# A change to a kernel

A Trainium2 kernel in raw Bass. Each change is traced through the code before it is run; then its result is given, and at the end why.

## The inputs

From the reference program:

~~~python
kernel_name = 'mk_vit_tower_d1_tok_img256_r4_30f2f9'
~~~

The reference program's inputs, by name, type and shape:

~~~text
x: float32 [4, 64, 64, 64]
L0_tok_qkv_w: float32 [192, 64]
L0_tok_qkv_b: float32 [192]
L0_tok_proj_w: float32 [64, 64]
L0_tok_proj_b: float32 [64]
L0_attn_W_dbc: float32 [64, 48]
L0_attn_W_dt: float32 [16, 64]
L0_attn_b_dt: float32 [64]
L0_attn_A_log: float32 [64, 16]
L0_attn_D: float32 [64]
L0_ffn_router_w: float32 [32, 64]
L0_ffn_router_b: float32 [32]
L0_ffn_W1: float32 [32, 64, 16]
L0_ffn_b1: float32 [32, 16]
L0_ffn_W2: float32 [32, 16, 64]
L0_ffn_b2: float32 [32, 64]
~~~

## The kernel

This version passes the check below. Parts that the changes do not touch are left out, as marked.

~~~python
from contextlib import ExitStack
import concourse.bass as bass
from concourse import mybir
F32 = mybir.dt.float32
I32 = mybir.dt.int32
BF16 = mybir.dt.bfloat16
ALU = mybir.AluOpType
ACT = mybir.ActivationFunctionType
AX = mybir.AxisListType
P = 128
C = 64
NH, HD = 8, 8
SIDE = 64
L = SIDE * SIDE
BATCH = 4
HALVES = 2
SLOTS = BATCH * L // P
QUADS = SLOTS // 4
CHUNKS = 8
WIN = 64
NS = 16
RANK = 16
NE, HID = 32, 16
# ... lines 24 to 27 left out
TAIL = 64
BLK = 504
BLOCKS = (L - TAIL) // BLK
# ... lines 31 to 35 left out
K_SINC = K_COSC + 8
K_HEAD = K_SINC + 8
K_COSR = K_HEAD + 2
# ... lines 39 to 41 left out
K_EYE = K_SEG + 8 * TAIL
K_WIN = K_EYE + NE
K_END = K_WIN + 2
def vit_layer(nc, x, qkv_w, qkv_b, proj_w, proj_b, w_dbc, w_dt, b_dt, a_log, d_skip,
              router_w, router_b, w1, b1, w2, b2, consts, out):
    ctx = ExitStack()
    with ctx:
        def sb(name, shape, dt=F32):
            return ctx.enter_context(nc.sbuf_tensor(name, shape, dt))
        def sem(name):
            return ctx.enter_context(nc.semaphore(name))
        psum = ctx.enter_context(nc.psum_tensor("psum", [P, 8, 512], F32))
        banks = [psum[:, i, :] for i in range(8)]
        kc = sb("kc", [P, K_END])
        h_all = sb("h_all", [P, SLOTS, C])
        big_a = sb("big_a", [P, HALVES * L])
        big_bc = sb("big_bc", [P, 2, HALVES * L])
        big_b, big_c = big_bc[:, 0, :], big_bc[:, 1, :]
        u_all = sb("u_all", [P, HALVES * L])
        w_v = sb("w_v", [P, P])
# ... lines 62 to 64 left out
        b_col = sb("b_col", [P, 1])
        d_col = sb("d_col", [P, 1])
        a_neg = sb("a_neg", [P, NS])
        ident = kc[:, K_IDENT:K_IDENT + P]
        xT, qkT = big_a, big_bc
        xT_cols = u_all
# ... lines 71 to 76 stand in the diff
            w_qkv_t = sb1("w_qkv_t", [P, 3 * C])
            wdt = sb1("wdt", [RANK, C])
            wd_t = sb1("wd_t", [RANK, P])
            wraw = sb1("wraw", [P, 2, C])
            wraw2 = sb1("wraw2", [C, 2, C])
# ... lines 82 to 104 left out
            qk_done, qk_act, qk_dve = sem("qk_done"), sem("qk_act"), sem("qk_dve")
            xin = h_all[:, :, :]
            def copy_x(eng, op, n, *kind):
# ... lines 108 to 110 left out
                for arr, r_step, c_step in ((xT, 8, 1), (xT_cols, 1, 8)):
                    at = j * WIN + rho * r_step + c4 * 4 * c_step
                    a = arr[:, at:at + 1]
                    dst = bass.AP(tensor=a.tensor, offset=a.offset,
                                  ap=[list(a.ap[0]), [c_step, 4], [4 * WIN, 32], [2 * r_step, 4]])
                    i = op(dst, bank, *kind)
                return i
            def copy_qk(eng, m, eta):
                half, qk, v = m // 16, m // 8 % 2, m % 8
                q = slice(64 * eta, 64 * eta + 64)
                dst = qkT[q, qk, half * L:half * L + L].rearrange("p (s r c) -> p s r c", r=8, c=8)
                dst = dst[:, :, :, v] if eta else dst[:, :, v, :]
                eng.wait_ge(qk_done, m + 1)
                src = banks[4 + m % 4][q, :].rearrange("p (s c) -> p s c", c=8)
                return dst, src, rbias[q, qk, v:v + 1], SCALE if qk == 0 else 1.0
            with nc.Block() as block:
                @block.sync
                def _(sp):
                    sp.dma_start(kc[:, :], consts).then_inc(kc_in, 16)
                    rows = x.rearrange("b (a z) col d -> (b a) (z col) d", z=2)
                    for ch in range(CHUNKS):
                        for w in range(2):
                            sp.dma_start(xin[:, ch * 16 + w:ch * 16 + 16:2, :],
                                         rows[:, ch * 16 + w * 8:ch * 16 + w * 8 + 8, :]).then_inc(x_in[ch], 16)
                    dup(sp, wd, w_dbc, scan_in)
                    dup(sp, b_col, b_dt.rearrange("(d o) -> d o", o=1), scan_in)
# ... lines 137 to 142 stand in the diff
                        act.dma_start(wraw[:, d, :], qkv_w[0:2 * C, :]).then_inc(w_in, 16)
                        act.dma_start(wraw2[:, d, :], qkv_w[2 * C:3 * C, :]).then_inc(w_in, 16)
                        act.dma_start(praw[:, d, :], proj_w).then_inc(w_in, 16)
                    act.dma_start(w_ext[C:C + 1, :], proj_b.rearrange("(o d) -> o d", o=1)).then_inc(row_in, 16)
                    act.dma_start(bv_col[:, :], qkv_b[2 * C:3 * C].rearrange("(d o) -> d o", o=1)).then_inc(row_in, 16)
# ... lines 148 to 151 left out
                    for m in range(32):
                        dst, psum_in, bias, scale = copy_qk(act, m, m % 2)
                        act.activation(dst, psum_in, ACT.Identity, bias=bias, scale=scale).then_inc(qk_act, 1)
# ... lines 155 to 158 left out
                def _(pool):
# ... lines 160 to 162 left out
                    pool.memset(w_v[:, :], 0.0).then_inc(zeroed, 1)
# ... lines 164 to 168 left out
                    for qk in range(2):
                        for eta in range(2):
                            def part(src):
                                v = src[:, qk * C:qk * C + C].rearrange("p (h e d) -> p h e d", e=2, d=4)
                                return v[:, :, eta, :].unsqueeze(1).broadcast_to([P, 8, 8, 4])
                            def trig(at):
                                v = kc[:, at:at + 32].rearrange("p (v d) -> p v d", d=4)
                                return v.unsqueeze(2).broadcast_to([P, 8, 8, 4])
                            dst = [rtmp[:, i].rearrange("p v (h d) -> p v h d", d=4) for i in range(2)]
                            pool.tensor_tensor(dst[0], part(w_qkv_t), trig(K_COSR), ALU.mult).then_inc(rot_made, 1)
                            pool.tensor_tensor(dst[1], part(w_swap), trig(K_SINR), ALU.mult).then_inc(rot_made, 1)
                            done += 2
                            pool.wait_ge(rot_made, done)
                            for w in range(2):
                                q = slice(64 * w, 64 * w + 64)
                                a, b = (rtmp[q, k].rearrange("p v (g n) -> p v g n", g=4) for k in range(2))
                                i = pool.tensor_tensor(rot[q, qk, eta, :, :, w, :], a, b, ALU.add)
                                i.then_inc(rot_made, 1)
# ... lines 187 to 192 stand in the diff
                    pe.wait_ge(w_in, 16 * 6)
                    pe.transpose(banks[2][:, 0:P], wraw[:, :, :], ident)
                    pe.transpose(banks[2][:, P:P + C], wraw2[:, :, :], kc[0:C, 0:C])
                    pe.transpose(banks[2][:, P + C:2 * P], praw[:, :, :], kc[0:C, 0:C]).then_inc(wt_done, 1)
                    pe.wait_ge(bqk_in, 16 * 4)
                    pe.matmul(banks[3][:, 0:2], kc[0:C, K_PERM:K_PERM + P], b_raw[0:C, :], start=True, stop=True,
                              skip_group_check=True).then_inc(wt_done, 1)
                    pe.matmul(banks[1][:, 0:2], kc[C:P, K_PERM:K_PERM + P], b_raw[C:P, :], start=True, stop=True,
# ... lines 201 to 216 left out
                    for half in range(2):
# ... lines 218 to 221 left out
                        by_row, by_col = (arr[:, half * L:half * L + L].rearrange("p (b s v n) -> p s b v n", b=2, v=8, n=8)
                                          for arr in (xT, xT_cols))
                        for n in range(16):
                            qk, v = n // 8, n % 8
                            m = half * 16 + n
                            if m >= 4:
                                pe.wait_ge(qk_act, m - 3)
                                pe.wait_ge(qk_dve, m - 3)
# ... lines 230 to 238 left out
                def _(dve):
# ... lines 240 to 244 left out
                    for w in range(2):
                        q = slice(64 * w, 64 * w + 64)
                        dve.tensor_copy(w_v[q, :].rearrange("p (e w n d) -> p w e n d", e=2, w=2, n=4)[:, w],
# ... lines 248 to 257 left out
                    for qk in range(2):
                        dve.tensor_scalar(rb_t[:, :], kc[:, K_COSC:K_COSC + 8], bqk[:, qk:qk + 1],
                                          SCALE if qk == 0 else 1.0, ALU.mult, ALU.mult).then_inc(prep, 1)
                        dve.tensor_scalar(rbias[:, qk, :], kc[:, K_SINC:K_SINC + 8], bqk_swap[:, qk:qk + 1],
                                          SCALE if qk == 0 else 1.0, ALU.mult, ALU.mult).then_inc(prep, 1)
# ... lines 263 to 281 left out
                    dve.scalar_tensor_tensor(w_out[:, C:P], nmean[:, :].broadcast_to([P, C]), 1.0 / C, w_out[:, 0:C],
                                             ALU.mult, ALU.add).then_inc(mean_done, 1)
                    for m in range(32):
                        dst, psum_in, bias, scale = copy_qk(dve, m, 1 - m % 2)
                        dve.tensor_scalar(dst, psum_in, scale, bias, ALU.mult, ALU.add).then_inc(qk_dve, 1)
                        if m == 15:
                            dve.wait_ge(wdt_turned, 1)
                            dve.tensor_copy(wd_t[:, :], banks[0][0:RANK, 0:P]).then_inc(wdt_copied, 1)
                    dve.wait_ge(wd_done, 1)
                    dve.wait_ge(wd_zeroed, 1)
                    for b in range(2):
                        q = slice(64 * b, 64 * b + 64)
# ... lines 294 to 305 stand in the diff
    ident = kc[:, K_IDENT:K_IDENT + P]
    with ExitStack() as ctx:
        def sb(name, shape, dt=F32):
# ... lines 309 to 322 stand in the diff
        xc = sb("xc", [P, 2, 4, C])
        sq = sb("sq", [P, 4, C])
        ssum = sb("ssum", [P, 4])
        var = sb("var", [P, 4])
# ... lines 327 to 335 stand in the diff
        inv_done, o_done, proj_done = sem("inv_done"), sem("o_done"), sem("proj_done")
        o_turned, o_copied = sem("o_turned"), sem("o_copied")
        h_done, xc_done = sem("h_done"), sem("xc_done")
        sq_done, ssum_done, var_done = sem("sq_done"), sem("ssum_done"), sem("var_done")
        rstd_done, xh_done = sem("rstd_done"), sem("xh_done")
        u_turned, u_copied = sem("u_turned"), sem("u_copied")
        LAST = QUADS + 3
        def steps(eng, body):
            for i in range(-2, LAST + 1):
                body(i, i % 2)
        def live(i, lag):
            return 0 <= i - lag < QUADS
        def first(i, lag=0):
            return i - lag <= 0
# ... lines 350 to 392 stand in the diff
                        pool.tensor_tensor(rstd[:, :], var[:, :], mhalf[:, :], ALU.pow).then_inc(rstd_done, 1)
                        pool.wait_ge(rstd_done, i - 2)
                        if not first(i, 3):
                            pool.wait_ge(u_turned, i - 3)
                        pool.tensor_tensor(xh[:, :, :], xc[:, 1 - par, :, :],
                                           rstd[:, :].unsqueeze(2).broadcast_to([P, 4, C]), ALU.mult
                                           ).then_inc(xh_done, 1)
                    if live(i, 2):
                        pool.wait_ge(xc_done, i - 1)
                        if not first(i, 2):
# ... lines 403 to 410 stand in the diff
                pe.wait_ge(ones_set, 2)
                def scores(i):
                    pe.wait_ge(k_masked, i + 1)
                    pe.wait_ge(q_masked, i + 1)
                    if not first(i):
                        pe.wait_ge(low_done, i * 2)
                    for f in range(2):
                        for b in range(2):
                            for g in range(4):
                                q, at = slice(32 * g, 32 * g + 32), f * 256 + b * P
                                m = pe.matmul(banks[g][:, at:at + P], q_st[q, f, b, :], k_st[q, f, b, :, :],
                                              start=True, stop=True, skip_group_check=True)
                                if f == 1 and b == 1:
                                    m.then_inc(scores_done, 1)
                def turn(i, f):
# ... lines 426 to 428 left out
                    for half in range(2):
                        if not (first(i) and f == 0):
                            pe.wait_ge(prob_t_done, i * 4 + (2 * f + half - 1))
                        for n in range(4):
                            at = half * 8 + n * 2
                            m = pe.transpose(banks[4 + half][:, n * P:n * P + P], prob[:, f, at:at + 2, :], ident)
                        m.then_inc(turned, 1)
                def products(i, par, f):
                    pe.wait_ge(prob_t_done, i * 4 + (2 * f + 2))
                    if f == 0:
                        pe.wait_ge(v_copied, i * 2 + 2)
                        if not first(i):
# ... lines 441 to 443 left out
                    for b in range(2):
                        for n in range(4):
                            for w in range(2):
                                at = ((2 * f + b) * 4 + n) * 18
                                m = pe.matmul(banks[6][64 * w:64 * w + 64, at:at + 18],
                                              prob_t[:, f, n * 2 + b, 64 * w:64 * w + 64], v_st[:, par, 2 * f + b, w, n, :],
# ... lines 450 to 452 left out
                def turn_o(i):
                    pe.wait_ge(o_done, i + 1)
                    if not first(i):
# ... lines 456 to 469 left out
                def values(i):
                    pe.wait_ge(x_staged, i * 16 + 16)
                    if not first(i):
                        pe.wait_ge(prob_t_done, i * 4)
                    for s in range(4):
                        for e in range(2):
                            m = pe.matmul(banks[5][64 * e:64 * e + 64, s * 64:s * 64 + 64], x_st[:, s % 2, s // 2, :],
                                          w_v[:, e, :], start=True, stop=True, skip_group_check=True)
# ... lines 478 to 485 left out
                def body(i, par):
                    if live(i, -1):
                        scores(i + 1)
                    if live(i, 4):
                        turn_u(i - 4, i)
                    if live(i, 0):
                        turn(i, 1)
                    if live(i, 1):
                        turn_o(i - 1)
                    if live(i, 0):
                        products(i, par, 0)
                        products(i, par, 1)
                    if live(i, -1):
                        values(i + 1)
                    if live(i, 1):
                        project(i - 1)
                    if live(i, -1):
                        turn(i + 1, 0)
                steps(pe, body)
            @block.scalar
            def _(act):
# ... lines 507 to 509 left out
                def copy_t(i, f):
                    for half in range(2):
                        act.wait_ge(turned, i * 4 + (2 * f + half + 1))
                        if half == 0 and not first(i):
# ... lines 514 to 516 left out
                def copy_v(i, par):
                    act.wait_ge(v_done, i * 2 + 2)
                    if not first(i, 1):
                        act.wait_ge(pv_done, i * 4 - 4)
                    for e in range(2):
                        q = slice(64 * e, 64 * e + 64)
                        dst = v_st[q, par, :, :, :, 9 * e:9 * e + 8].rearrange("p s w n d -> p (s w n) d")
                        act.activation(dst, banks[5][q, 0:256].rearrange("p (s d) -> p s d", d=HD), ACT.Copy
                                       ).then_inc(v_copied, 1)
                def copy_o(i):
                    act.wait_ge(o_turned, i + 1)
                    if not first(i):
# ... lines 529 to 531 left out
                act.wait_ge(ones_set, 2)
                def body(i, par):
                    if live(i, 4):
                        act.wait_ge(u_turned, i - 3)
                        j = i - 4
                        at = j // 2 * 512 + par * 32
                        act.activation(raster(u_all, at), banks[6][:, 0:256].rearrange(
                            "p (k r x) -> p k r x", k=2, r=8), ACT.Copy).then_inc(u_copied, 1)
                    if live(i, 0):
                        copy_t(i, 1)
                    if live(i, 1):
                        copy_o(i - 1)
                    if live(i, -1):
                        exps(i + 1, 0)
                        copy_v(i + 1, 1 - par)
                        copy_t(i + 1, 0)
                        exps(i + 1, 1)
                    if live(i, 1):
                        act.wait_ge(proj_done, i)
                        if not first(i, 2):
                            act.wait_ge(xh_done, i - 2)
                        act.activation(xc[:, 1 - par, :, :], projected[:, :, 1, :], ACT.Copy).then_inc(xc_done, 1)
                        act.activation(h_all[:, bass.ds(i * 4 - 4, 4), :], projected[:, :, 0, :], ACT.Copy
                                       ).then_inc(h_done, 1)
# ... lines 556 to 566 stand in the diff
                    dve.tensor_reduce(top[:, f, :].rearrange("p (g h) -> p g h", g=4), sc, AX.X, ALU.max).then_inc(top_done, 1)
                    dve.wait_ge(top_done, i * 2 + (f + 1))
                    if not first(i):
                        dve.wait_ge(turned, i * 4 + (2 * f - 2))
                    dve.tensor_tensor(prob[:, f].rearrange("p (g h) k -> p g h k", g=4), sc,
                                      top[:, f, :].rearrange("p (g h) -> p g h", g=4).unsqueeze(3).broadcast_to([P, 4, 4, WIN]),
                                      ALU.subtract).then_inc(low_done, 1)
                def normalise(i):
# ... lines 575 to 578 left out
                    if not first(i):
                        dve.wait_ge(o_turned, i)
                    dve.tensor_tensor(o_st[:, :, :], pv, inv[:, :].unsqueeze(2).broadcast_to([P, 32, 9]), ALU.mult
                                      ).then_inc(o_done, 1)
                def body(i, par):
                    if live(i, -1):
                        lower(i + 1, 0)
                        lower(i + 1, 1)
                    if live(i, 0):
                        normalise(i)
                    if live(i, 2):
                        dve.wait_ge(sq_done, i - 1)
                        dve.tensor_reduce(ssum[:, :], sq[:, :, :], AX.X, ALU.add).then_inc(ssum_done, 1)
                        dve.wait_ge(ssum_done, i - 1)
                        dve.tensor_scalar(var[:, :], ssum[:, :], 1.0 / C, LN_EPS, ALU.mult, ALU.add
                                          ).then_inc(var_done, 1)
                steps(dve, body)
def raster(arr, at):
    a = arr[:, bass.ds(at, 7 * SIDE + 32)]
    return bass.AP(tensor=a.tensor, offset=a.offset, ap=[list(a.ap[0]), [16, 2], [SIDE, 8], [1, 16]],
                   dep_tracking_offset=a.dep_tracking_offset)
def scan_and_experts(nc, t, moe, out):
    with ExitStack() as ctx:
        def sb(name, shape, dt=F32):
            return ctx.enter_context(nc.sbuf_tensor(name, shape, dt))
# ... lines 604 to 611 left out
        with ExitStack() as scan_ctx:
            selective_scan(nc, scan_ctx, t, moe)
        experts(nc, ctx, t, out)
def selective_scan(nc, ctx, t, moe):
# ... lines 616 to 618 left out
    kc, psum, u, y, du, later, w_delta, wd, b_col, d_col, a_neg = (
        t[n] for n in ("kc", "psum", "u", "y", "du", "later", "w_delta", "wd", "b_col", "d_col", "a_neg"))
    ident = kc[:, K_IDENT:K_IDENT + P]
    def sb(name, shape, dt=F32):
        return ctx.enter_context(nc.sbuf_tensor(name, shape, dt))
    def sem(name):
        return ctx.enter_context(nc.semaphore(name))
    STEP = 1024
    CH = HALVES * L // STEP
    PIECE = 4 * P
    KNEE = 16.0
    ones = sb("ones", [P, 1])
# ... lines 631 to 637 left out
    RING = 3
# ... lines 639 to 647 left out
    wide = flat[:, 0:2 * NS * P].rearrange("p (n a t) -> p n a t", a=2, t=TAIL)
# ... lines 649 to 651 left out
    u_tail, later_tail, du_tail, y_tail = (
        buf[:, :].rearrange("p (a t) -> p a t", a=2)[:, :, L - TAIL:L] for buf in (u, later, du, y))
    def chunk(k):
        return k % 2 * L + (3 - k // 2) * STEP
# ... lines 656 to 689 left out
    def rest(eng, mine, some, start, full, near, none=lambda states: None):
        with eng.If(some > 0):
            with eng.Fori(SLOW, NS) as n:
                start(n)
                is_far = eng.value_load(alive_n[0:1, bass.ds(n, 1)], min_val=0, max_val=P)
                is_near = eng.value_load(alive_n[0:1, bass.ds(n + NS, 1)], min_val=0, max_val=P)
# ... lines 696 to 706 left out
    with nc.Block() as block:
        @block.sync
        def _(sp):
            for d in range(2):
                sp.dma_start(rw[:, d, :], router_w).then_inc(moe_in, 16)
            sp.dma_start(rb_row[:, :], router_b.partition_broadcast(P)).then_inc(moe_in, 16)
            for g in range(4):
                sp.dma_start(b1c[:, g:g + 1], b1[8 * g:8 * g + 8, :].rearrange("e (h o) -> (e h) o", o=1)
                             ).then_inc(moe_in, 16)
            for j in range(3):
                sp.dma_start(b2r[32 * j:32 * j + 32, :], b2).then_inc(moe_in, 16)
            for d in range(2):
                sp.dma_start(w1x[64 * d:64 * d + 64, :, :], w1.rearrange("e d h -> d e h")).then_inc(moe_in, 16)
            sp.dma_start(w2x[:, :, :], w2.rearrange("(g e) h d -> (e h) g d", g=4)).then_inc(moe_in, 16)
            sp.wait_ge(moe_in, 16 * 13)
        @block.tensor
        def _(pe):
# ... lines 724 to 740 left out
            pe.transpose(psum[:, 7, 0:NE], rw[:, :, :], kc[0:NE, 0:NE]).then_inc(rw_turned, 1)
# ... lines 742 to 745 left out
            pe.matmul(psum[0:1, 7, 0:2 * NS], ones[:, :], alive[:, :], start=True, stop=True).then_inc(count_done, 1)
# ... lines 747 to 757 left out
            def body(q, blk, wb, wc):
                if not (isinstance(q, int) and q == 0):
                    pe.wait_ge(term_done, q)
                else:
                    pe.wait_ge(delta_done, CH)
                    pe.wait_ge(w_made, 8)
                for k, w, done in ((0, wb, b_done), (2, wc, c_done)):
                    if k == 2 and not (isinstance(q, int) and q == 0):
                        pe.wait_ge(out_done, q)
                    for half in range(HALVES):
                        m = pe.matmul(psum[:, k + half, 0:BLK], w[:, :],
                                      u[:, half * L + blk * BLK:half * L + blk * BLK + BLK], start=True, stop=True)
                    m.then_inc(done, 1)
# ... lines 771 to 777 left out
            with pe.If(alive_of[0][0] > 0):
                for k in range(BLOCKS):
                    body(k, k, w_b[0], w_c[0])
            with pe.Else():
                with pe.If(alive_of[0][1] > 0):
                    skip(pe, mine, 0, BLOCKS - 1)
                    body(BLOCKS - 1, BLOCKS - 1, w_b[0], w_c[0])
                with pe.Else():
                    skip(pe, mine, 0, BLOCKS)
            with pe.If(alive_of[1][0] > 0):
                for k in range(BLOCKS):
                    body(BLOCKS + k, k, w_b[1], w_c[1])
            with pe.Else():
                with pe.If(alive_of[1][1] > 0):
                    body(BLOCKS, BLOCKS - 1, w_b[1], w_c[1])
# ... lines 793 to 797 left out
            def full(n):
                for k in range(BLOCKS):
                    body(n * BLOCKS + k, k, w_b[0], w_c[0])
            def near(n):
                body(n * BLOCKS + (BLOCKS - 1), BLOCKS - 1, w_b[0], w_c[0])
# ... lines 803 to 903 left out
        def _(pool):
            pool.memset(later[:, L - 1:L], 0.0).then_inc(last_set, 1)
            pool.memset(later[:, 2 * L - 1:2 * L], 0.0).then_inc(last_set, 1)
            pool.tensor_tensor(wide[:, 0:NS], u_tail.unsqueeze(1).broadcast_to([P, NS, 2, TAIL]),
                               wd[:, RANK:RANK + NS].unsqueeze(2).unsqueeze(3).broadcast_to([P, NS, 2, TAIL]),
                               ALU.mult).then_inc(wide_b, 1)
            pool.memset(ones[:, :], 1.0).then_inc(const_set, 1)
# ... lines 911 to 924 left out
            def tail_argument(m):
# ... lines 926 to 928 left out
                pool.tensor_tensor(tail_a[:, m * 1024:m * 1024 + 1024].rearrange("p (n a t) -> p n a t", a=2, t=TAIL),
                                   a_neg[:, m * 8:m * 8 + 8].unsqueeze(2).unsqueeze(3).broadcast_to(wide_t),
                                   later_tail.unsqueeze(1).broadcast_to(wide_t), ALU.mult).then_inc(tail_arg, 1)
            def times_u(k):
                pool.wait_ge(suffix_done, k + 1)
                pool.tensor_tensor(du[:, part(k)], du[:, part(k)], u[:, part(k)], ALU.mult).then_inc(du_pool, 1)
            def tail_times(j):
                pool.wait_ge(tail_ln, j // 2 + 1)
                pool.wait_ge(du_pool, 2)
                pool.tensor_tensor(tail_a[:, piece(j)].rearrange("p (n a t) -> p n a t", a=2, t=TAIL),
                                   tail_a[:, piece(j)].rearrange("p (n a t) -> p n a t", a=2, t=TAIL),
                                   du_tail.unsqueeze(1).broadcast_to([P, 4, 2, TAIL]), ALU.mult).then_inc(tail_du, 1)
# ... lines 941 to 962 left out
            def duc(q, blk, r):
                pool.wait_ge(lnc_done, q + 1)
                pool.wait_ge(du_pool, CH)
                pool.tensor_tensor(cums[r], cums[r], block_of(du, blk), ALU.mult).then_inc(duc_done, 1)
# ... lines 967 to 972 left out
            def tail_product(j):
                pool.wait_ge(tail_sum, j + 1)
                pool.wait_ge(tail_gain, j + 1)
                pool.tensor_tensor(tail_a[:, piece(j)], tail_a[:, piece(j)], tail_b[:, piece(j)], ALU.mult
# ... lines 977 to 1014 left out
            def start(n):
# ... lines 1016 to 1018 left out
                pool.tensor_copy(a_n[:, :], a_neg[:, bass.ds(n, 1)]).then_inc(rep_staged, 1)
                pool.wait_ge(rep_staged, n * 5 + 1)
                for w, at in ((w_b[0], RANK), (w_c[0], RANK + NS)):
                    for b in range(2):
                        q = slice(64 * b, 64 * b + 64)
                        pool.tensor_copy(w[q, q], wd[q, bass.ds(n + at, 1)].to_broadcast([64, 64])
# ... lines 1025 to 1036 left out
        def _(dve):
            dve.memset(knee[:, :], KNEE).then_inc(knee_set, 1)
            dve.memset(rwx[:, :, :], 0.0).then_inc(rwx_zeroed, 1)
            dve.tensor_scalar(knee_b[:, :], b_col[:, :], -1.0, KNEE, ALU.mult, ALU.add).then_inc(knee_set, 1)
# ... lines 1041 to 1044 left out
            dve.tensor_tensor(wide[:, NS:2 * NS], u_tail.unsqueeze(1).broadcast_to([P, NS, 2, TAIL]),
                              wd[:, RANK + NS:RANK + 2 * NS].unsqueeze(2).unsqueeze(3).broadcast_to([P, NS, 2, TAIL]),
                              ALU.mult).then_inc(wide_c, 1)
# ... lines 1048 to 1053 left out
            def suffix(k):
                dve.wait_ge(delta_done, k + 1)
                at, n = chunk(k), STEP
                if k >= CH - 2:
                    at, n = at + 1, STEP - 1
                first = 0.0
                if k >= 2:
                    dve.wait_ge(suffix_done, k - 1)
                    first = later[:, chunk(k) + STEP - 1:chunk(k) + STEP]
                dve.tensor_tensor_scan(backwards(later, at - 1, n), unit.to_broadcast([P, n]), backwards(du, at, n),
                                       first, ALU.mult, ALU.add).then_inc(suffix_done, 1)
            def tail_times_b(j):
                dve.wait_ge(tail_bc, j + 1)
                dve.wait_ge(tail_du, j + 1)
                dve.tensor_tensor(tail_a[:, piece(j)], tail_a[:, piece(j)], psum[:, WIDE_BANK[j], :], ALU.mult
                                  ).then_inc(tail_term, 1)
            def tail_run(j):
                dve.wait_ge(tail_term, j + 1)
                for at in (j * PIECE, j * PIECE + 2 * P):
                    m = dve.tensor_tensor_scan(tail_a[:, at:at + 2 * P], segments, tail_a[:, at:at + 2 * P], 0.0,
                                               ALU.mult, ALU.add)
                m.then_inc(tail_sum, 1)
            def tail_times_c(j):
                dve.wait_ge(tail_bc, j + 5)
                dve.wait_ge(tail_rec, 1)
                dve.tensor_tensor(tail_b[:, piece(j)], tail_b[:, piece(j)], psum[:, WIDE_BANK[j + 4], :], ALU.mult
                                  ).then_inc(tail_gain, 1)
            dve.tensor_scalar(carried, u_tail, d_col[:, 0:1], None, ALU.mult).then_inc(tail_y, 1)
# ... lines 1082 to 1087 left out
            for m, last in enumerate((L - TAIL - BLK - 1, L - TAIL - 1)):
                dve.tensor_tensor(low[:, m:m + 1], later[:, last:last + 1], later[:, L + last:L + last + 1],
                                  ALU.min).then_inc(rmin_done, 1)
            dve.wait_ge(rmin_done, 2)
            dve.tensor_tensor(decay, a_neg[:, :].unsqueeze(1).broadcast_to([P, 2, NS]),
                              low.unsqueeze(2).broadcast_to([P, 2, NS]), ALU.mult).then_inc(rmin_done, 1)
# ... lines 1094 to 1127 left out
            def body(q, r, fresh):
                a = cums[r]
                dve.wait_ge(b_done, q + 1)
                dve.wait_ge(duc_done, q + 1)
                dve.tensor_tensor(a, a, psum[:, 0:2, 0:BLK], ALU.mult).then_inc(term_done, 1)
                dve.wait_ge(term_done, q + 1)
                for half in range(HALVES):
                    first = 0.0 if fresh else cums[(r - 1) % RING][:, half, BLK - 1:BLK]
                    m = dve.tensor_tensor_scan(a[:, half, :], unit.to_broadcast([P, BLK]), a[:, half, :],
                                               first, ALU.mult, ALU.add)
                m.then_inc(sum_done, 1)
                dve.wait_ge(sum_done, q + 1)
                dve.wait_ge(rec_done, q + 1)
                if not (isinstance(q, int) and q < 1):
                    dve.wait_ge(y_added, q)
                dve.tensor_tensor(ratio, a, psum[:, 5:7, 0:BLK], ALU.mult).then_inc(ratio_done, 1)
                dve.wait_ge(ratio_done, q + 1)
                dve.wait_ge(c_done, q + 1)
                dve.tensor_tensor(ratio, ratio, psum[:, 2:4, 0:BLK], ALU.mult).then_inc(out_done, 1)
            def whole(q):
                r = q if isinstance(q, int) else 0
                for k in range(BLOCKS):
                    body(q + k, (r + k) % RING, k == 0)
            def carry(n, r):
                dve.wait_ge(tail_y, n * 2 + 1)
                for half in range(HALVES):
                    g = tail_b[:, n * P + half * TAIL:n * P + half * TAIL + TAIL] if isinstance(n, int) else (
                        tail_b[:, bass.ds(n * P + half * TAIL, TAIL)])
                    dve.scalar_tensor_tensor(carried[:, half, :], g, cums[r][:, half, BLK - 1:BLK], carried[:, half, :],
                                             ALU.mult, ALU.add).then_inc(tail_y, 1)
# ... lines 1158 to 1163 left out
            with dve.Else():
                with dve.If(alive_of[0][1] > 0):
                    skip(dve, mine, 0, BLOCKS - 1)
                    body(BLOCKS - 1, (BLOCKS - 1) % RING, True)
# ... lines 1168 to 1174 left out
            with dve.Else():
                with dve.If(alive_of[1][1] > 0):
                    body(BLOCKS, BLOCKS % RING, True)
# ... lines 1178 to 1187 left out
            def near(n):
                body(n * BLOCKS + (BLOCKS - 1), (BLOCKS - 1) % RING, True)
# ... lines 1190 to 1197 left out
def backwards(arr, at, n):
    ap = arr[:, at + n - 1:at + n]
    return bass.AP(tensor=ap.tensor, offset=ap.offset, ap=[list(ap.ap[0]), [-1, n]])
def store_quad(eng, out, src, i, done):
    at = i // 2 * 512 + i % 2 * 32 + i // 16 * L
    flat = out.rearrange("b t d -> (b t) d")
    for k in range(2):
        for b2 in range(2):
            a = flat[bass.ds(at + (k * 16 + b2 * L), 1), :]
            dst = bass.AP(tensor=a.tensor, offset=a.offset, ap=[[SIDE * C, 8], [C, 16], [1, C]],
                          dep_tracking_offset=a.dep_tracking_offset)
            eng.dma_start(dst, src[:, 2 * k + b2, :]).then_inc(done, 16)
def experts(nc, ctx, t, out):
    kc, psum, y, h_all, w1x, w2x, b1c, b2p, rwx, rb_row = (
        t[n] for n in ("kc", "psum", "y", "h_all", "w1x", "w2x", "b1c", "b2p", "rwx", "rb_row"))
    ident = kc[:, K_IDENT:K_IDENT + P]
    def sb(name, shape, dt=F32):
        return ctx.enter_context(nc.sbuf_tensor(name, shape, dt))
    def sem(name):
        return ctx.enter_context(nc.semaphore(name))
# ... lines 1218 to 1239 left out
    power_set, masks_set = sem("m_power_set"), sem("masks_set")
# ... lines 1241 to 1254 left out
    def steps(eng, body):
        for i in range(LAST + 1):
            body(i)
    def live(i, lag):
        return not isinstance(i, int) or 0 <= i - lag < QUADS
    def first(i, lag=0):
        return isinstance(i, int) and i - lag <= 0
    with nc.Block() as block:
        @block.sync
        def _(sp):
            with sp.Fori(0, QUADS) as i:
                sp.wait_ge(out_made, i + 1)
                store_quad(sp, out, out_st[:, :, :], i, stored)
            sp.wait_ge(stored, QUADS * 64)
        @block.gpsimd
        def _(pool):
            pool.memset(mhalf[:, :], -0.5).then_inc(power_set, 1)
            pool.tensor_copy(ident_b[:, :], ident).then_inc(masks_set, 1)
            pool.tensor_scalar(off[:, :, :], kc[:, K_EYE:K_EYE + NE].unsqueeze(2).to_broadcast([P, NE, HID]),
                               1.0, BIG, ALU.subtract, ALU.mult).then_inc(masks_set, 1)
            pool.wait_ge(power_set, 1)
            def body(i):
                if not live(i, 0):
                    return
                pool.wait_ge(xc_done, i + 1)
                pool.tensor_tensor(sq[:, :, :], xc[:, :, :], xc[:, :, :], ALU.mult).then_inc(sq_done, 1)
                pool.wait_ge(var_done, i + 1)
                pool.tensor_tensor(rstd[:, :], var[:, :], mhalf[:, :], ALU.pow).then_inc(rstd_done, 1)
                pool.wait_ge(rstd_done, i + 1)
                if not first(i):
                    pool.wait_ge(x_turned, i)
                pool.tensor_tensor(xh[:, :, :], xc[:, :, :], rstd[:, :].unsqueeze(2).broadcast_to([P, 4, C]),
                                   ALU.mult).then_inc(xh_done, 1)
            steps(pool, body)
        @block.tensor
        def _(pe):
# ... lines 1291 to 1303 left out
            def body(i):
                if live(i, 0):
                    pe.wait_ge(y_staged, i + 1)
                    if not first(i):
                        pe.wait_ge(h_done, i)
                    if not first(i, 3):
# ... lines 1310 to 1375 left out
        def _(act):
# ... lines 1377 to 1384 left out
            def body(i):
                if live(i, -1):
                    act.wait_ge(y_turned, i + 1)
                    stage_y(i + 1)
                if live(i, 2):
                    act.wait_ge(mark_turned, i - 1)
                    act.activation(mark_t[:, :, :].rearrange("p b q -> p (b q)"), psum[0:96, 2, :], ACT.Copy
                                   ).then_inc(mark_copied, 1)
                if live(i, 1):
                    act.wait_ge(x_turned, i)
                    act.activation(x_t[:, (i - 1) % 2, :, :].rearrange("p k t -> p (k t)"), psum[:, 1, 0:256], ACT.Copy
                                   ).then_inc(x_copied, 1)
                if live(i, 2):
                    if not first(i, 2):
                        act.wait_ge(o_done, i * 2 - 4)
                    relu(i, 0)
                    relu(i, 1)
                    relu(i, 3)
                    act.wait_ge(o_done, i * 2 - 2)
                    if not first(i, 2):
                        act.wait_ge(o_turned, i - 2)
                    act.activation(o_t[:, :, :].rearrange("p k t -> p (k t)"), psum[:, 6, 0:256], ACT.Copy
                                   ).then_inc(o_copied, 1)
            steps(act, body)
        @block.vector
        def _(dve):
            def body(i):
                if live(i, 0):
# ... lines 1413 to 1422 left out
                    dve.scalar_tensor_tensor(xc[:, :, :], nsum[:, :].unsqueeze(2).broadcast_to([P, 4, C]),
                                             1.0 / C, h, ALU.mult, ALU.add).then_inc(xc_done, 1)
# ... lines 1425 to 1443 left out
                if live(i, 1):
                    dve.wait_ge(logits_done, i)
                    dve.tensor_tensor(lg[:, :, :], psum[:, 1, 256:256 + 4 * NE].rearrange("p (s e) -> p s e", s=4),
                                      rb_row[:, :].unsqueeze(1).broadcast_to([P, 4, NE]), ALU.add).then_inc(lg_done, 1)
# ... lines 1448 to 1511 left out
~~~

## The check

Each version is built for the chip and then run in the instruction-level simulator with its race detector on. The run must end, and the outputs must be finite and agree with the reference within bounds. A version can fail by a data race, a semaphore race, a deadlock, NaN or inf, wrong values, a read of memory that it has not written, or a refusal by the build. The simulator fills memory that was never written with NaN and refuses most reads of bytes that still belong to an earlier tile.

## Change 1, to the kernel above

~~~diff
--- before.py
+++ after.py
@@ -71,6 +71,14 @@
         def dup(eng, dst, src, s):
             for half in range(2):
                 eng.dma_start(dst[64 * half:64 * half + 64], src).then_inc(s, 16)
+        early = ctx.enter_context(ExitStack())
+        def sb0(name, shape, dt=F32):
+            return early.enter_context(nc.sbuf_tensor(name, shape, dt))
+        at = dict(kc=kc, xT=xT, qkT=qkT, raw=sb0("raw", [P, 2, 2, 4, WIN]), x_st=sb0("x_st", [P, 2, 2, WIN]),
+                  q_st=sb0("q_st", [P, 2, 2, P]), k_st=sb0("k_st", [P, 2, 2, 2, WIN]),
+                  v_st=sb0("v_st", [P, 2, 4, 2, 4, 18]), v_zeroed=sem("v_zeroed"), ones_set=sem("ones_set"),
+                  qk_staged=(sem("qk_staged0"), sem("qk_staged1")), x_staged=sem("x_staged"),
+                  k_masked=sem("k_masked"), q_masked=sem("q_masked"))
         with ExitStack() as st1:
             def sb1(name, shape, dt=F32):
                 return st1.enter_context(nc.sbuf_tensor(name, shape, dt))
@@ -137,6 +145,11 @@
                     dup(sp, d_col, d_skip.rearrange("(d o) -> d o", o=1), scan_in)
                     dup(sp, a_neg, a_log, scan_in)
                     sp.dma_start(wdt[:, :], w_dt).then_inc(scan_in, 16)
+                    sp.wait_ge(qk_act, 16)
+                    sp.wait_ge(qk_dve, 16)
+                    for i in range(2):
+                        fetch_qk(sp, at, i)
+                    fetch_x(sp, at, 0)
                 @block.scalar
                 def _(act):
                     for d in range(2):
@@ -187,6 +200,15 @@
                             done += 2
                             pool.wait_ge(rot_made, done)
                             pool.sem_inc(rot_ready, 1)
+                    v_st = at["v_st"]
+                    pool.memset(v_st[:, :, :, :, :, :], 0.0).then_inc(at["v_zeroed"], 1)
+                    pool.wait_ge(at["v_zeroed"], 1)
+                    for e in range(2):
+                        ones = v_st[64 * e:64 * e + 64, :, :, :, :, 9 * e + 8:9 * e + 9]
+                        pool.memset(ones.rearrange("p a s w n o -> p (a s w n) o"), 1.0).then_inc(at["ones_set"], 1)
+                    pool.wait_ge(at["ones_set"], 2)
+                    pool.wait_ge(at["qk_staged"][0], 128)
+                    mask_qk(pool, at, 0)
                 @block.tensor
                 def _(pe):
                     pe.wait_ge(kc_in, 16)
@@ -294,12 +316,34 @@
                         dve.tensor_copy(w_delta[q, q], banks[1][q, 0:C]).then_inc(wd_copied, 1)
                     dve.wait_ge(a_done, 1)
                     dve.tensor_scalar(a_neg[:, :], a_neg[:, :], -1.0, None, ALU.mult).then_inc(a_done, 1)
-        attention(nc, dict(kc=kc, h_all=h_all, xT=xT, qkT=qkT, w_v=w_v[:, :].rearrange("p (e n) -> p e n", e=2),
+        attention(nc, dict(at, h_all=h_all, w_v=w_v[:, :].rearrange("p (e n) -> p e n", e=2),
                            w_out=w_out, banks=banks, psum=psum, u_all=u_all))
+        early.close()
         scan_and_experts(nc, dict(kc=kc, psum=psum, h_all=h_all, u=u_all, y=big_b, du=big_a, later=big_c,
                                   spare=(w_v, w_out), w_delta=w_delta, wd=wd, b_col=b_col, d_col=d_col,
                                   a_neg=a_neg),
                          (router_w, router_b, w1, b1, w2, b2), out)
+def fetch_qk(sp, t, i):
+    qkT, raw, qk_staged = t["qkT"], t["raw"], t["qk_staged"]
+    for eta in range(2):
+        for g in range(4):
+            a, b = 64 * eta + 16 * g, 32 * g + 16 * eta
+            sp.dma_start(raw[b:b + 16, i % 2, :, :, :].rearrange("p q s k -> p q (s k)"),
+                         qkT[a:a + 16, :, bass.ds(i * 256, 256)]).then_inc(qk_staged[i % 2], 16)
+def fetch_x(sp, t, i):
+    a = t["xT"][:, bass.ds(i * (2 * WIN) + i // 16 * (L // 2), L // 2 + 2 * WIN)]
+    src = bass.AP(tensor=a.tensor, offset=a.offset, ap=[list(a.ap[0]), [L // 2, 2], [1, 2 * WIN]],
+                  dep_tracking_offset=a.dep_tracking_offset)
+    sp.dma_start(t["x_st"][:, :, :, :].rearrange("p b f k -> p b (f k)"), src).then_inc(t["x_staged"], 16)
+def mask_qk(pool, t, i):
+    kc, raw = t["kc"], t["raw"]
+    wide = [P, 4, 2, WIN]
+    head, win = (kc[:, at:at + 2].unsqueeze(1).unsqueeze(3).broadcast_to(wide) for at in (K_HEAD, K_WIN))
+    q, k = (raw[:, i % 2, n].unsqueeze(2).broadcast_to(wide) for n in range(2))
+    pool.tensor_tensor(t["k_st"][:, :, :, :, :].rearrange("p f b h k -> p (f b) h k"), k, head, ALU.mult
+                       ).then_inc(t["k_masked"], 1)
+    pool.tensor_tensor(t["q_st"][:, :, :, :].rearrange("p f b (w k) -> p (f b) w k", w=2), q, win, ALU.mult
+                       ).then_inc(t["q_masked"], 1)
 def attention(nc, t):
     kc, h_all, xT, qkT, u_all, banks, psum = (t[n] for n in ("kc", "h_all", "xT", "qkT", "u_all", "banks", "psum"))
     w_v, w_out = t["w_v"], t["w_out"]
@@ -309,14 +353,9 @@
             return ctx.enter_context(nc.sbuf_tensor(name, shape, dt))
         def sem(name):
             return ctx.enter_context(nc.semaphore(name))
-        raw = sb("raw", [P, 2, 2, 4, WIN])
-        x_st = sb("x_st", [P, 2, 2, WIN])
-        q_st = sb("q_st", [P, 2, 2, P])
-        k_st = sb("k_st", [P, 2, 2, 2, WIN])
         top = sb("top", [P, 2, 16])
         prob = sb("prob", [P, 2, 16, WIN])
         prob_t = sb("prob_t", [P, 2, 8, P])
-        v_st = sb("v_st", [P, 2, 4, 2, 4, 18])
         inv = sb("inv", [P, 32])
         o_st = sb("o_st", [P, 32, 9])
         o_t = sb("o_t", [72, 4 * P])
@@ -327,9 +366,9 @@
         mhalf = sb("mhalf", [P, 4])
         rstd = sb("rstd", [P, 4])
         xh = sb("xh", [P, 4, C])
-        power_set, v_zeroed, ones_set = sem("power_set"), sem("v_zeroed"), sem("ones_set")
-        qk_staged, x_staged = (sem("qk_staged0"), sem("qk_staged1")), sem("x_staged")
-        k_masked, q_masked = sem("k_masked"), sem("q_masked")
+        power_set = sem("power_set")
+        q_st, k_st, x_st, v_st, ones_set, qk_staged, x_staged, k_masked, q_masked = (t[n] for n in (
+            "q_st", "k_st", "x_st", "v_st", "ones_set", "qk_staged", "x_staged", "k_masked", "q_masked"))
         scores_done, top_done, low_done, prob_done = sem("scores_done"), sem("top_done"), sem("low_done"), sem("prob_done")
         turned, prob_t_done, pv_done = sem("turned"), sem("prob_t_done"), sem("pv_done")
         v_done, v_copied = sem("v_done"), sem("v_copied")
@@ -350,43 +389,19 @@
         with nc.Block() as block:
             @block.sync
             def _(sp):
-                def fetch(i, par):
-                    if not first(i, 1):
-                        sp.wait_ge(k_masked, i - 1)
-                        sp.wait_ge(q_masked, i - 1)
-                    for eta in range(2):
-                        for g in range(4):
-                            a, b = 64 * eta + 16 * g, 32 * g + 16 * eta
-                            sp.dma_start(raw[b:b + 16, par, :, :, :].rearrange("p q s k -> p q (s k)"),
-                                         qkT[a:a + 16, :, bass.ds(i * 256, 256)]).then_inc(qk_staged[par], 16)
-                def fetch_x(i):
-                    if not first(i):
+                def body(i, par):
+                    if live(i, -1) and i >= 1:
+                        sp.wait_ge(k_masked, i)
+                        sp.wait_ge(q_masked, i)
+                        fetch_qk(sp, t, i + 1)
+                    if live(i, 0) and i >= 1:
                         sp.wait_ge(v_done, i * 2)
-                    a = xT[:, bass.ds(i * (2 * WIN) + i // 16 * (L // 2), L // 2 + 2 * WIN)]
-                    src = bass.AP(tensor=a.tensor, offset=a.offset, ap=[list(a.ap[0]), [L // 2, 2], [1, 2 * WIN]],
-                                  dep_tracking_offset=a.dep_tracking_offset)
-                    sp.dma_start(x_st[:, :, :, :].rearrange("p b f k -> p b (f k)"), src).then_inc(x_staged, 16)
-                def body(i, par):
-                    if live(i, -1):
-                        fetch(i + 1, 1 - par)
-                    if live(i, 0):
-                        fetch_x(i)
+                        fetch_x(sp, t, i)
                 steps(sp, body)
             @block.gpsimd
             def _(pool):
                 pool.memset(mhalf[:, :], -0.5).then_inc(power_set, 1)
                 pool.wait_ge(power_set, 1)
-                def masks(i, par):
-                    pool.wait_ge(qk_staged[par], i // 2 * 128 + 128)
-                    if not first(i):
-                        pool.wait_ge(scores_done, i * 4)
-                    wide = [P, 4, 2, WIN]
-                    head, win = (kc[:, at:at + 2].unsqueeze(1).unsqueeze(3).broadcast_to(wide) for at in (K_HEAD, K_WIN))
-                    q, k = (raw[:, par, n].unsqueeze(2).broadcast_to(wide) for n in range(2))
-                    pool.tensor_tensor(k_st[:, :, :, :, :].rearrange("p f b h k -> p (f b) h k"), k, head, ALU.mult
-                                       ).then_inc(k_masked, 1)
-                    pool.tensor_tensor(q_st[:, :, :, :].rearrange("p f b (w k) -> p (f b) w k", w=2), q, win, ALU.mult
-                                       ).then_inc(q_masked, 1)
                 def body(i, par):
                     if live(i, 3):
                         pool.wait_ge(var_done, i - 2)
@@ -403,8 +418,10 @@
                             pool.wait_ge(ssum_done, i - 2)
                         pool.tensor_tensor(sq[:, :, :], xc[:, par, :, :], xc[:, par, :, :], ALU.mult
                                            ).then_inc(sq_done, 1)
-                    if live(i, -2):
-                        masks(i + 2, par)
+                    if live(i, -2) and i >= -1:
+                        pool.wait_ge(qk_staged[par], (i + 2) // 2 * 128 + 128)
+                        pool.wait_ge(scores_done, i * 4 + 8)
+                        mask_qk(pool, t, i + 2)
                 steps(pool, body)
             @block.tensor
             def _(pe):
@@ -556,11 +573,6 @@
                 steps(act, body)
             @block.vector
             def _(dve):
-                dve.memset(v_st[:, :, :, :, :, :], 0.0).then_inc(v_zeroed, 1)
-                dve.wait_ge(v_zeroed, 1)
-                for e in range(2):
-                    ones = v_st[64 * e:64 * e + 64, :, :, :, :, 9 * e + 8:9 * e + 9]
-                    dve.memset(ones.rearrange("p a s w n o -> p (a s w n) o"), 1.0).then_inc(ones_set, 1)
                 def lower(i, f):
                     sc = psum[:, 0:4, f * 256:f * 256 + 256].rearrange("p g (h k) -> p g h k", k=WIN)
                     dve.wait_ge(scores_done, i * 4 + 4)
~~~

### Trace

1. Hunks in order.
 - Hunk 1: an `early` ExitStack holds `raw`, `x_st`, `q_st`, `k_st`, `v_st`, and eight semaphores go on the outer `ctx`. The dict `at` collects them.
 - Hunk 2: block-1 `sp` waits `qk_act`/`qk_dve` 16, then runs `fetch_qk` for 0 and 1 and `fetch_x` for 0.
 - Hunk 3: block-1 `pool` clears `v_st`, sets its ones, waits `qk_staged[0]` and runs `mask_qk` 0.
 - Hunk 4: `attention` receives `dict(at, ...)`, `early.close()` follows, and three helpers appear.
 - Hunks 5 and 6: attention's own allocations of those names go.
 - Hunk 7: attention `sp` starts at fetch 2 and x 1.
 - Hunk 8: attention `pool` starts at mask 1.
 - Hunk 9: the DVE memsets of `v_st` go.

2. Do `fetch_qk` 0 and 1 read only finished bytes? They read `qkT[a:a+16, :, bass.ds(i * 256, 256)]`, columns 0..511 of both planes, which lie in half 0 (columns 0..4095). `copy_qk` gives `half, qk, v = m // 16, m // 8 % 2, m % 8`, so m = 0..15 covers half 0, both planes and all eight v. For each m, ACT writes eta = m%2 and DVE writes eta = 1-m%2. Sixteen increments on each semaphore therefore cover both 64-partition groups, and each engine increments once per m on the writing instruction itself. `sp.wait_ge(qk_act, 16)` and `sp.wait_ge(qk_dve, 16)` order all of them.

3. Could the ACT and DVE writes that continue (m = 16..31) touch those bytes? Their destination is `qkT[q, qk, half * L:half * L + L]` with half = 1, columns 4096..8191 of each plane. The fetch takes columns 0..511 of each plane. The byte sets are disjoint, though one plane's writes lie between the two planes' reads. Only a checker that took bounding ranges would object, and nothing shown says it does.

4. Is xT ready for `fetch_x` 0? The offset is 0 and the pattern is [2048, 2], [1, 128]: columns 0..127 and 2048..2175, all in half 0. The wait is on Q/K copies, not on the x copies. The chain is x copy, PE, `qk_done`, copies, `qk_act`. `by_row` is a view of all of xT's half 0 split by v, and n = 0..15 runs every v for each qk. The matmuls behind m = 0..15 thus read all those columns, so the writes must precede them. PE's waits in lines 201 to 216 are left out, but the passing result depends on that order. Closed by the transitive chain.

5. Is `raw` fully written? `b = 32 * g + 16 * eta` gives 0, 16, 32, 48, ..., 112: eight blocks of 16 partitions, 128 in all. Each is 2 x 256 elements on both sides. Eight DMAs of 16 make 128 on `qk_staged[i % 2]`: slot 0 for i = 0, slot 1 for i = 1. `pool.wait_ge(at["qk_staged"][0], 128)` is the full total, so no partial completion can meet it. The Trainium skill's DMA page warns that DMAs in flight sharing a semaphore can fill each other's count; that bites only below the total. Fetch 2, the next increment of slot 0, waits for `k_masked` and `q_masked` 1, after that wait.

6. Can block 1 deadlock? `sp` issues all its loads, `wdt` last, before the new waits, so no load is held back. The pool's new wait comes after the last `rot_ready` increment, and `@block.tensor` follows directly, so no later pool instruction feeds PE. m = 0..15 needs PE, ACT and DVE only. Chain: `rot_ready`, PE, copies, `sp` fetch, pool mask. No cycle.

7. Pool operands. The memset of `v_st` is followed by `v_zeroed` 1, then the two ones memsets on partitions 0..63 at column 8 and 64..127 at column 17. The wait orders the overwrites; the Trainium skill's GPSIMD page says consecutive Pool instructions are no barrier across cores, and the waits cover that. All operands are SBUF, which the engine can access. `mask_qk` 0 reads `kc` at K_HEAD and K_WIN. The same queue has already read `kc` through `trig(K_COSR)`, and one DMA filled all of `kc`. Shapes: k is [P,4,2,64] times head, into `k_st` as (2·2),2,64; `q_st` splits 128 into 2 x 64. They agree.

8. Does `v_st` lose a guard? PE and ACT in attention still run `wait_ge(ones_set, 2)`, and the count is still two. The removed DVE lines carried only their own wait.

9. Attention `sp` trips. i = -2, -1, 0: nothing. i = 1: waits masks ≥ 1, fetch 2 into slot 0, whose reader mask 0 is finished; then `v_done` ≥ 2 and x 1. The old fetch 2 waited i-1 = 1, the same. i = 15: waits 15, fetch 16; then `v_done` 30. i = 30: fetch 31, after masks ≥ 30 (0..29). i = 31: x 31 only. `x_staged` reaches i*16+16 as `values` expects; x 0 is the early one.

10. Attention `pool` trips. i = -2: live but stopped by `i >= -1`, so mask 0 is not repeated. i = -1: par = 1, `qk_staged[1]` ≥ 128, `scores_done` ≥ 4, mask 1. `scores(0)` increments once per g at f = b = 1, giving 4, and needs only masks of 1, which block 1 supplied. i = 0: slot 0 ≥ 256, `scores_done` ≥ 8, mask 2. Slot 0 reaches 256 from fetch 2, which `sp` issues at i = 1 after mask 0, but `sp` has no earlier wait there. i = 29: mask 31, slot 1 ≥ 15*128+128 = 2048 (16 fetches), scores ≥ 124 (31 quads). Totals agree, no cycle.

11. Do DMAs left in flight at the end of block 1 matter? Fetch 1 and x 0 are awaited in attention by `qk_staged[1]` and `x_staged`. Their sources, xT and qkT, are only read in attention, whose printed writes go to `u_all` and `h_all`. Their targets are in `early`, still open.

12. Names and lifetime. `dict(at, ...)` supplies `kc`, `xT`, `qkT`, and the call adds `h_all`, `w_v`, `w_out`, `banks`, `psum`, `u_all`. `copy_x` and `trig` use `at` only as their own local or parameter. Allocation nests: early, then st1 closed, then attention closed, then `early.close()`. The scan therefore gets its former space.

13. Space in block 1. `early` is 4096 + 1024 + 2048 + 2048 + 4608 = 13824 bytes per partition beside st1. In attention the same 13824 bytes already lay beside `prob` 8192, `prob_t` 8192, `o_t` 2048, `xc` 2048, `o_st` 1152, `sq` and `xh` 1024 each, about 23 KiB. Printed st1 items are smaller: `w_qkv_t` 768, `wdt` 256, `wd_t` 512, `wraw` and `wraw2` 512 each, `rtmp` about 2048, `rot` about 8192. St1's left-out lines hide a full total, but attention's peak looks higher. Eight semaphores stay reserved through the later phases; those counts are left out too.

14. Weighing: no fault is met. The riskiest new access is `fetch_x` 0 reading xT in block 1; the wait on `qk_act` 16, through matmuls that read all of half 0, closes it. Remaining doubt is hidden lines, space and the interleaved plane reads of step 3. The forecast is a pass.

Verdict before the run: it passes the check (chance of passing: 86 in 100).

### Result

The version passed the check. It also gave the right result on a Trainium2 chip.

## Why change 1 passed

A near version failed with a data race:

~~~text
RaceCondition: Single-core race (core 0)
WRITE(raw) without proper synchronization with prior op READ(raw) which is Pool instruction #36, but this WRITE is only synchronized with Pool instructions through #34. The current op is SDMA packets on HWDGE queue of SP (qSPDynamicHW) engines 0,1,2,3,4,5,6,7,8,9,10,11,12,13,14,15 (#52 on engine 0).
Prior Instruction I-1000 :  PL TensorTensor wait:S[scores_done]>=4 out=[dt.float32@k_st_set:[[512, 128], [1, 512]]] in=[dt.float32@raw_set+768:[[1024, 128], [64, 4], [0, 2], [1, 64]], dt.float32@kc_set+272:[[916, 128], [0, 4], [1, 2], [0, 64]]] op=AluOpType.mult  update:S[k_masked]++1
[cut]
~~~

From that version to this one:

~~~diff
--- before.py
+++ after.py
@@ -392,6 +392,6 @@
                 def body(i, par):
                     if live(i, -1) and i >= 1:
-                        sp.wait_ge(k_masked, i - 1)
-                        sp.wait_ge(q_masked, i - 1)
+                        sp.wait_ge(k_masked, i)
+                        sp.wait_ge(q_masked, i)
                         fetch_qk(sp, t, i + 1)
                     if live(i, 0) and i >= 1:
~~~

The easiest place to break is the reuse of a `raw` slot in attention. `fetch_qk(sp, t, i + 1)` overwrites slot `(i + 1) % 2`, last read by mask i-1. Each mask increments `k_masked` and `q_masked` once, masks 0..i-1 make i increments, so the wait must be for i: `sp.wait_ge(k_masked, i)` and `sp.wait_ge(q_masked, i)`.

The near version waited for `i - 1`, the old function's bound, where i named the fetched quad; here the fetched quad is i+1. At i = 2 it waited for 1, which mask 0 alone meets, then wrote quad 3 into slot 1.

The message names the pair's read: `raw_set+768`, which is slot 1 (512) plus plane 1 (256), `wait:S[scores_done]>=4`, `update:S[k_masked]++1`, so mask 1's K product. The write is an SP-queue DMA, by the code most likely fetch 3. "only synchronized with Pool instructions through #34" against #36 fits the missing increment. With `i`, i = 2 waits for 2 and both products of mask 1 are complete. Fetch 2 at i = 1 was not the pair reported; the block boundary likely ordered mask 0.

The rule comes from the code's counts and the message.

The trace in hindsight. The forecast was right. Step 9 decided it: fetch 2 after mask 0, fetch 31 after masks 0..29, both recounted and true. It did not try i = 2, the trip that failed in the near version, but its i = 15 and i = 30 trips carry the same rule; step 14 called `fetch_x` 0 the riskiest access instead.

Steps 1 and 13 are false: "eight semaphores"; the `at` dict makes seven. Step 11 is false in "whose printed writes go to `u_all` and `h_all`"; they also reach `v_st`, `prob` and `xc`, though no printed write reaches xT or qkT.

Steps 4 and 13 leaned on left-out matmul operands and allocations. The pass settles step 3's interleaved planes for the checker, and the space doubt.

To carry over. When a prefetch loop into two slots is re-indexed so that the loop variable no longer names the fetched item, recount each reuse wait as the number of reader increments through the slot's previous occupant, on the first trip that reuses each slot.
